# A change to a kernel

A Trainium2 kernel in raw Bass. Each change is traced through the code before it is run; then its result is given, and at the end why.

## The inputs

From the reference program:

~~~python
kernel_name = 'mk_gnn_preln_d2_gnn_r8_d6ea26'
~~~

The reference program's inputs, by name, type and shape:

~~~text
x: float32 [12500, 96]
src: int32 [400000]
dst: int32 [400000]
edge_attr_32: float32 [400000, 32]
edge_weight: float32 [400000]
L0_gnn_mW1: float32 [128, 96]
L0_gnn_mb1: float32 [96]
L0_gnn_mW2: float32 [96, 96]
L0_gnn_mb2: float32 [96]
L0_gnn_gW1: float32 [128, 96]
L0_gnn_gb1: float32 [96]
L0_gnn_gW2: float32 [96, 1]
L0_gnn_gb2: float32 [1]
L0_gnn_uW1: float32 [192, 96]
L0_gnn_ub1: float32 [96]
L0_gnn_uW2: float32 [96, 96]
L0_gnn_ub2: float32 [96]
L0_gnn_ln_g: float32 [96]
L0_gnn_ln_b: float32 [96]
L1_gnn_W0: float32 [96, 96]
L1_gnn_b0: float32 [96]
L1_gnn_W1: float32 [96, 96]
L1_gnn_b1: float32 [96]
L1_gnn_Wr0: float32 [96, 96]
L1_gnn_br0: float32 [96]
L1_gnn_Wr1: float32 [96, 96]
L1_gnn_br1: float32 [96]
~~~

## The kernel

This version passes the check below. Parts that the changes do not touch are left out, as marked.

~~~python
import contextlib
import concourse.bass as bass
import concourse.mybir as mybir
from concourse.alu_op_type import AluOpType as ALU
F32 = mybir.dt.float32
I32 = mybir.dt.int32
BF16 = mybir.dt.bfloat16
F16 = mybir.dt.float16
ACT = mybir.ActivationFunctionType
AX = mybir.AxisListType
N = 12500
E = 400000
D = 96
ED = 32
P = 128
EPS = 1e-5
TILES_PER_CHUNK = 7
CHUNK = P * TILES_PER_CHUNK
CHUNKS = -(-N // CHUNK)
NODES = CHUNKS * CHUNK
CF = TILES_PER_CHUNK * D
QUAD = 4
GROUP = 8
QUADS_PER_ITER = 4
GROUPS_PER_ITER = 2
TILES_PER_ITER = QUAD * QUADS_PER_ITER
ITERS = -(-E // (P * TILES_PER_ITER))
QUADS = ITERS * QUADS_PER_ITER
GROUPS = ITERS * GROUPS_PER_ITER
TILES = ITERS * TILES_PER_ITER
# ... lines 31 to 45 stand in the diff
PAD_GROUPS = -(-(EDGES - E) // (P * GROUP))
QUAD_SPARED = [min(QUAD - 1, max(0, PAD_TILES - QUAD * s)) for s in range(QUADS_PER_ITER)]
GROUP_SPARED = [min(GROUP - 1, max(0, PAD_TILES - GROUP * b)) for b in range(GROUPS_PER_ITER)]
# ... lines 49 to 53 left out
WIDTH = 20
# ... lines 55 to 60 left out
OCTETS = SIDE_TILES // OCTET
# ... lines 62 to 64 left out
STEP_TILES = max(STEP_SIZE) * GROUP
UNIT_STEPS = 4
UNIT_GROUPS = UNIT_STEPS // 2 * PAIR_GROUPS
MAIN_GROUPS = MAIN_TILES // GROUP
# ... lines 69 to 76 left out
BANK_BLOCKS = (24, 25, 24, 25)
BANK_FIRST = (0, 24, 49, 73)
# ... lines 79 to 81 left out
BANK_Z = tuple(b * FAN + (b >= HALF_BLOCKS) for b in BANK_FIRST)
# ... lines 83 to 98 left out
PASSES = 2 * (N // WINDOW + 1)
# ... lines 100 to 107 left out
BUILD_FROM = ITERS - OCTETS
OCTET_PAIRS = OCTETS // 2
SLICES = BUILD_FROM
SLICE = SIDE_TILES // SLICES
ALL_PREP = 35
UPD_ROWS = D + 3
def after(engine, semaphore, value):
    if not (isinstance(value, int) and value <= 0):
        engine.wait_ge(semaphore, value)
class Steps:
    def __init__(self, engine, semaphore, base):
        self.engine, self.semaphore, self.base, self.n = engine, semaphore, base, 0
    def did(self, instruction):
        self.n += 1
        return instruction.then_inc(self.semaphore, 1)
    def wait(self):
        self.engine.wait_ge(self.semaphore, self.base + self.n)
# ... lines 125 to 135 left out
def build(nc, io):
    ctx = contextlib.ExitStack()
    with ctx:
# ... lines 139 to 146 left out
        def sb_in(phase, name, shape, dt=F32):
            return phase.enter_context(nc.sbuf_tensor(name, shape, dt))
# ... lines 149 to 153 left out
        mix_scale = [dram(f"mix_scale{l}", [D, NODES]) for l in range(2)]
        mix_add = [dram(f"mix_add{l}", [D, NODES]) for l in range(2)]
        feat_src = dram("feat_src", [D, NODES])
        adjacency = [dram(f"adjacency{i}", [HALF_PIECES, P, OCTETS, PIECE_Z]) for i in range(2)]
        feat_keep = [dram(f"feat_keep{l}", [D, NODES]) for l in range(2)]
# ... lines 159 to 162 left out
        acc = sb("acc", [P, ACC])
        with contextlib.ExitStack() as edges_phase:
            rel = sb_in(edges_phase, "rel", [P, TILES])
            weight = sb_in(edges_phase, "weight", [P, TILES])
            attr = [sb_in(edges_phase, f"attr{b}", [P, 2 * P]) for b in range(GROUPS_PER_ITER)]
            w_attr = sb_in(edges_phase, "w_attr", [P, QUAD * H2])
            lim_g = sb_in(edges_phase, "lim_g", [GB, 8, 4])
            diag = sb_in(edges_phase, "diag", [GB, 5, GB])
# ... lines 171 to 176 stand in the diff
            w_src = sb_in(source_phase, "w_src", [D + 1, H2])
            centring = sb_in(source_phase, "centring", [D, D])
        with contextlib.ExitStack() as edges_phase:
            prod = sb_in(edges_phase, "prod", [P, QUAD, D])
            msg = [sb_in(edges_phase, f"msg{b}", [P, QUAD, ACC_ROWS]) for b in range(2)]
            hot = [sb_in(edges_phase, f"hot{b}", [P, QUAD, WINDOW]) for b in range(2)]
        with contextlib.ExitStack() as conv_phase:
            hot_own = [sb_in(conv_phase, f"conv_hot{b}", [P, GROUP * WINDOW]) for b in range(2)]
            feat_half = sb_in(conv_phase, "feat_half", [D, HALF])
        work_end = sb("work_end", [P, 1752])
        with contextlib.ExitStack() as conv_phase:
            ring = [sb_in(conv_phase, f"ring{i}", [P, UNIT_OCTETS, PIECE_Z]) for i in range(RING)]
            rows_more = sb_in(conv_phase, "rows_more", [P, GROUP * D])
            hot_more = sb_in(conv_phase, "hot_more", [P, GROUP * WINDOW])
        with contextlib.ExitStack() as edges_phase:
            side_res = sb_in(edges_phase, "side_res", [P, 5, SIDE_TILES], BF16)
            side_z = sb_in(edges_phase, "side_z", [P, SIDE_TILES], F16)
            with contextlib.ExitStack() as prep_phase:
                never = sb_in(prep_phase, "never", [P, MASKED])
                prep_i = [sb_in(prep_phase, f"prep_i{i}", [P, SLICE], I32) for i in range(3)]
                prep = [sb_in(prep_phase, f"prep{i}", [P, SLICE]) for i in range(13)]
                prep_rel = sb_in(prep_phase, "prep_rel", [P, SLICE])
            blocks = [sb_in(edges_phase, f"blocks{h}", [P, BLOCKS, OCTET_FANS]) for h in range(2)]
            y_first = [sb_in(edges_phase, f"one_hot_src0{t}", [P, 3, P], BF16) for t in range(QUAD)]
            z_s = [[None] + [sb_in(edges_phase, f"one_hot_dst{q}{t}", [P, 2 * Z_PAD], BF16) for t in range(1, QUAD)]
# ... lines 202 to 221 left out
        base_f = sb("base_f", [P, GROUPS])
        base_i = sb("base_i", [1, GROUPS], I32)
        first_base = sb("first_base", [P, GROUPS])
# ... lines 225 to 227 left out
        pass_f = sb("pass_f", [P, PASSES])
# ... lines 229 to 238 left out
        zero = sb("zero", [P, 1])
# ... lines 240 to 276 left out
        src_ids = [sb(f"src_ids{b}", [P, GROUP], I32) for b in range(GROUPS_PER_ITER)]
        hid = [hid_all[:, QUAD * H2 * s:QUAD * H2 * (s + 1)].rearrange("p (t f) -> p t f", f=H2)
               for s in range(QUADS_PER_ITER)]
        logit = [b[:, CF:CF + QUAD] for b in buf_h]
        gate_t = [b[:, CF + QUAD:CF + 2 * QUAD] for b in buf_h]
        count_i = hid_all[:, QUAD * H2 * 3:QUAD * H2 * 3 + 2 * Z_PAD].bitcast(I32)
        rows_own = [hid_all[:, GROUP * D * b:GROUP * D * (b + 1)] for b in range(3)]
        rows_of = [[rows_own[0], rows_own[1]],
                   [feat_space[0][:, 0:GROUP * D], feat_space[1][:, 0:GROUP * D], rows_own[2], rows_more[:, :]]]
        hots_of = [[hot_own[0][:, :], x_c[0][:, 0:GROUP * WINDOW]],
                   [hot_own[1][:, :], buf_h[1][:, 0:GROUP * WINDOW], buf_b[1][:, 0:GROUP * WINDOW], hot_more[:, :]]]
        conv_g = [[t.rearrange("p (t f) -> p t f", f=D) for t in step] for step in rows_of]
        conv_s = [[t.rearrange("p (t w) -> p t w", w=WINDOW) for t in step] for step in hots_of]
        streams = hid_all[:, 3 * GROUP * D:]
        conv_ids = [streams[:, STEP_TILES * j:STEP_TILES * (j + 1)].bitcast(I32) for j in range(2)]
        conv_rel = [streams[:, STEP_TILES * j:STEP_TILES * (j + 1)] for j in range(2, 4)]
        conv_wt = [streams[:, STEP_TILES * j:STEP_TILES * (j + 1)] for j in range(4, 6)]
        side_base = streams[0:1, 6 * STEP_TILES:6 * STEP_TILES + UNIT_QUADS].bitcast(I32)
# ... lines 295 to 297 left out
        dst_i = dst_f.bitcast(I32)
        lim = setup_edges[:, TILES:TILES + 2 * GROUPS].rearrange("p (m g) -> p m g", m=2)
        span = sb("span", [GB, 2])
        top = sb("top", [P, 2])
        top_i = sb("top_i", [P, 2], I32)
        pa = ps("pa", 1024)
        pb = ps("pb", 1024)
        sg = [ps("sg0", 512), ps("sg1", 512)]
# ... lines 306 to 312 stand in the diff
        gate_ps, own_ps = pa[0:D, 0:HALF], pa[0:D, 512:512 + HALF]
        side_ps = [px[0:D, 0:FANS], const[0:D, 0:FANS]]
        side_all_ps = px[:, 4 * D:4 * D + P]
# ... lines 316 to 318 left out
        s_setup = sem("setup_steps")
# ... lines 320 to 334 left out
        s_ids = [sem(f"ids_in{b}") for b in range(GROUPS_PER_ITER)]
        s_attr = [sem(f"attr_in{b}") for b in range(GROUPS_PER_ITER)]
        s_gath = [sem(f"gathered{s}") for s in range(QUADS_PER_ITER)]
# ... lines 338 to 345 left out
        s_seg = sem("segment_sums")
        s_acc = sem("accumulated")
        s_shift = sem("windows_moved")
# ... lines 349 to 388 left out
        tb = [{k: sem(f"table{l}_{k}") for k in ("mm", "scaled", "out")} for l in range(2)]
        cv = [{k: sem(f"conv{l}_{k}") for k in
# ... lines 391 to 398 left out
        cb = [{k: sem(f"comb{l}_{k}") for k in ("in0", "in1", "steps", "kept")} for l in range(2)]
# ... lines 400 to 438 left out
        def over_chunks(eng, body, begin=0):
            for c in range(begin, 2):
                body(c, c, 0)
            with eng.Fori(1, CHUNKS // 2 - 1) as pair:
                c = eng.snap(pair * 2)
# ... lines 444 to 447 left out
        def is_at(c, *chunks):
            return isinstance(c, int) and c in chunks
# ... lines 450 to 457 left out
        def wait_apart(eng, semaphore, value):
            eng.wait_ge(semaphore, value)
            if not isinstance(value, int):
                eng.sem_inc(s_passed, 1)
        def load_rounds(eng):
            return eng.value_load(rounds_i[0:1, 0:1], min_val=1, max_val=N // WINDOW + 1)
        def gathered(it, unit, spared):
            return it * (16 * unit) + 16 * (unit - spared)
        def gathers_back(pool, semaphores, counts, s_round):
            pool.inc_swdge_sem(semaphores, counts, mode="sub").then_inc(s_round, 1)
        def edge_pass(eng, rounds, iteration, round_end=None, part=None, round_start=None, alone=0, end=None):
            with eng.Fori(0, rounds) as r:
# ... lines 470 to 480 stand in the diff
                    for h in range(2):
                        o = eng.snap(w * 2 + h) if not isinstance(w, int) else w * 2 + h
# ... lines 483 to 495 stand in the diff
                    pair(w, False)
                pair(OCTET_PAIRS - 1, True)
                if round_end:
                    round_end(r)
        def load_passes(eng):
            eng.wait_ge(s_passes, 1)
            return eng.value_load(passes_i[0:1, 0:1], min_val=1, max_val=PASSES)
# ... lines 503 to 506 left out
        def rows_gathered(m, j, slot):
            return m * (16 * GROUP) + 16 * (GROUP - CONV_SPARED[group_of(j, slot)])
        def table_chunk(c, k=0, m=TILES_PER_CHUNK):
            return table_sb[:, bass.ds(c * CF + D * k, D * m)]
        def half_chunk(t, h):
            return t[:, bass.ds(h * HALF, HALF)]
        def whole_chunk(t, c):
            return t[:, bass.ds(c * CHUNK, CHUNK)]
        def transposes(src):
            for k in range(TILES_PER_CHUNK):
                last = nc.tensor.transpose(pa[0:D, 512 * (k // 4) + P * (k % 4):512 * (k // 4) + P * (k % 4 + 1)],
                                           src[:, k * D:(k + 1) * D], ident[:, :])
            return last
        @block.sync
        def _(sp):
# ... lines 522 to 536 left out
            rounds = load_rounds(sp)
# ... lines 538 to 552 left out
            def store_blocks(o, nb, h, i):
                if i == 0:
                    wait_apart(sp, s_evac, nb * PARTS + (PARTS + EVAC_CREDIT))
# ... lines 556 to 562 stand in the diff
                            wait_apart(sp, s_gath[s], gathered(it - 1, QUAD, QUAD_SPARED[s]))
                    sp.dma_start(src_ids[b][:, :], chunk(io["src"], it * 2 + b)).then_inc(s_ids[b], 16)
                    if not first:
                        sp.wait_ge(s_attr_mm, QUADS_PER_ITER * (n - 1) + 2 * b + 2)
                    sp.dma_start(attr[b][:, :], chunk(io["attr"], it * 2 + b)).then_inc(s_attr[b], 16)
                    if build:
                        o, nb, h, _ = build
                        if not (isinstance(o, int) and o < 2):
                            store_blocks(o - 2, nb - 2, h, b)
            def load_side_edges(c, done):
                cols = bass.ds(MAIN_TILES + c * SLICE, SLICE)
                sp.dma_start(prep_i[0][:, :], io["src_side"][:, bass.ds(c * SLICE, SLICE)]).then_inc(s_prep_in, 16)
                sp.dma_start(prep_i[1][:, :], io["dst"][:, cols]).then_inc(s_prep_in, 16)
                sp.dma_start(prep_i[2][:, :], io["dst"][0:1, cols].partition_broadcast(P)).then_inc(s_prep_in, 16)
            def keep_side_rel(c, done):
                wait_apart(sp, s_prep, done * ALL_PREP + ALL_PREP)
                sp.dma_start(rel_keep[:, bass.ds(MAIN_TILES + MASKED + c * SLICE, SLICE)],
# ... lines 580 to 582 left out
            def edges_end(r):
                o0 = sp.snap(r * OCTETS)
                for h in range(2):
                    for i in range(2):
                        store_blocks(OCTETS - 2 + h, o0 + (OCTETS - 2 + h), h, i)
# ... lines 588 to 629 left out
            for l in range(2):
# ... lines 631 to 634 left out
                def load_edges(j, k, late, u=0):
                    tile0, width = GROUP * group_of(k, 0, u), GROUP * STEP_SIZE[j]
                    sp.dma_start(conv_rel[j][:, 0:width],
                                 rel_keep[:, bass.ds(late * MAIN_TILES + tile0, width)]).then_inc(s_conv_edges[j], 16)
                    sp.dma_start(conv_wt[j][:, 0:width],
                                 io["weight"][:, bass.ds(late * SIDE_TILES + tile0, width)]).then_inc(s_conv_edges[j], 16)
# ... lines 641 to 646 left out
                def load_base(u, s=cv[l]):
                    sp.dma_start(side_base, io["side_base"][0:1, bass.ds(u * UNIT_QUADS, UNIT_QUADS)]).then_inc(s["base"], 16)
                def load_mix_half(h, s=mx, l=l):
                    sp.dma_start(feat_half[:, :], half_chunk(feat_keep[l], h)).then_inc(s["in"], 16)
                    sp.dma_start(dinv_c, dinv_halves[bass.ds(h, 1), :].partition_broadcast(D)).then_inc(s["in"], 16)
# ... lines 652 to 673 left out
                sp.sem_inc(cv[l]["acc"], ACC_CREDIT)
# ... lines 675 to 735 left out
        def _(pool):
            do = Steps(pool, s_pool_const, 0)
            for fill in (lambda: pool.memset(w_attr[:, :], 0.0),
# ... lines 739 to 742 left out
                         lambda: pool.iota(count_i, pattern=[[1, 2 * Z_PAD]], base=0, channel_multiplier=0),
                         lambda: pool.memset(h_t[0][D:D + 1, :], 1.0),
                         lambda: pool.memset(h_t[1][D:D + 1, :], 1.0),
                         lambda: pool.memset(hid[0][:, :, :], 0.0),
# ... lines 747 to 752 stand in the diff
            pool.memset(acc[:, :], 0.0).then_inc(s_acc0[0], 1)
            pool.wait_ge(s_acc0[0], 1)
            def inverse_root(i, out):
# ... lines 756 to 764 left out
            rounds = load_rounds(pool)
            for p in range(2):
                pool.wait_ge(s_h_out[p], 16 * (CHUNKS // 2))
                pool.wait_ge(s_feat_src[p], 16 * (CHUNKS // 2))
            pool.memset(never[:, :], NEVER).then_inc(s_never, 1)
# ... lines 770 to 776 stand in the diff
                    if not first:
                        wait_apart(pool, s_gated, QUADS_PER_ITER * (n - 1) + s + 1)
                    for t in range(QUAD_SPARED[s] if first else 0, QUAD):
                        j = QUAD * (s % 2) + t
                        pool.indirect_dma_start(
                            out=hid[s][:, t, :], out_offset=None, in_=src_rows,
# ... lines 783 to 789 stand in the diff
            def x_plus_b(c, p, pair):
                pool.wait_ge(s_up_in[p], 32 * pair + 32)
                pool.tensor_tensor(tiles(x_c[p][:, :]), tiles(x_c[p][:, :]), per_feature(ln_b[:, :]),
                                   ALU.add).then_inc(s_x_b, 1)
            def update(c, p, pair):
# ... lines 795 to 799 left out
                pool.tensor_copy(columns(acc, c, D), zero[0:D, :].to_broadcast([D, CHUNK])).then_inc(s_acc0[1], 1)
# ... lines 801 to 808 left out
            for l in range(2):
# ... lines 810 to 812 left out
                def gather_group(n, j, slot, spared, s=cv[l], l=l):
                    wait_apart(pool, s["seg"], n + (SEG_CREDIT - PAIR_GROUPS + 1))
                    for t in range(spared, GROUP):
                        col = GROUP * slot + t
                        pool.indirect_dma_start(
                            out=conv_g[j][slot][:, t, :], out_offset=None, in_=conv_rows[l],
                            in_offset=bass.IndirectOffsetOnAxis(ap=conv_ids[j][:, col:col + 1], axis=0),
# ... lines 820 to 828 left out
                with pool.Fori(0, passes) as p:
# ... lines 830 to 834 left out
                    wait_apart(pool, cv[l]["acc"], n0 + (MAIN_GROUPS + ACC_CREDIT))
# ... lines 836 to 838 left out
                if l == 0:
                    wait_apart(pool, s_round[1], passes + 1)
                    pool.sem_inc(s_round[2], 1)
                    with pool.Fori(0, CHUNKS) as c:
                        pool.wait_ge(cb[0]["steps"], COMB_STEPS * c + COMB_READ)
                        pool.tensor_copy(columns(acc, c, D), zero[0:D, :].to_broadcast([D, CHUNK])).then_inc(s_acc0[2], 1)
        @block.tensor
        def _(pe):
            pe.wait_ge(s_pool_const, POOL_CONSTANTS)
# ... lines 848 to 851 left out
            for m, bank in ((0, pa), (1, pb)):
                for q in range(4):
                    last = nc.tensor.transpose(bank[0:GB, P * q:P * (q + 1)],
                                               lim[:, m, GB * q:GB * (q + 1)], ident[:, :])
            last.then_inc(s_setup_pe, 1)
            pe.wait_ge(s_setup, 14)
            nc.tensor.matmul(sg[0][:, 0:GB], ones[0:GB, :], diag[:, 4, :], start=True, stop=True)
            for q in range(4):
                last = nc.tensor.matmul(sg[1][:, GB * q:GB * (q + 1)], ones[0:GB, :], diag[:, q, :],
                                        start=True, stop=True)
            last.then_inc(s_setup_pe, 1)
            pe.wait_ge(s_ready, 1)
            def products(c, p):
                pe.wait_ge(s_src_ht, 4 * c + 2)
                banks = [(table_slot, k, m, D + 1, w_src) for _, k, m in TABLE_SLOTS]
                banks += [(lambda k: node_slot(table_ps, k), k, m, D, centring) for k, m in NODE_SLOTS]
                for i, (slot, k0, m, rows, w) in enumerate(banks):
                    after(pe, s_src_ev, SRC_COPIES * (c - 1) + i + 1)
                    for k in range(k0, k0 + m):
                        last = nc.tensor.matmul(slot(k), tile_cols(h_t[p], k, rows), w[:, :], start=True, stop=True)
                    last.then_inc(s_src_mm, 1)
            def source(c, p, pair):
                pe.wait_ge(s_src_h, c + 1)
                after(pe, s_src_ht, 4 * c)
# ... lines 876 to 880 left out
            rounds = load_rounds(pe)
            pe.wait_ge(s_src_ev, SRC_COPIES * CHUNKS)
            def attr_product(n, s, free):
                if s % 2 == 0:
                    pe.wait_ge(s_attr[s // 2], 16 * n + 16)
                if free:
                    pe.wait_ge(s_added, QUADS_PER_ITER * n + s - 1)
                for h in range(2):
                    last = nc.tensor.matmul(
                        attr_ps[s % 2][:, 512 * h:512 * h + 2 * H2], attr[s // 2][:, P * (s % 2):P * (s % 2 + 1)],
                        w_attr[:, 2 * H2 * h:2 * H2 * (h + 1)], start=True, stop=True)
                last.then_inc(s_attr_mm, 1)
            def bank_free(i):
# ... lines 894 to 899 stand in the diff
                    side_off[0:1, :], engines=[mybir.EngineType.PE], min_val=0, max_val=LAST_PLACE,
                    skip_runtime_bounds_check_because="DVE has bounded them")
                return [(0, *places[0:QUAD - 1]), (0, *places[QUAD - 1:])]
            def build_part(i, nb, places):
# ... lines 904 to 907 left out
                m, first, z0 = BANK_BLOCKS[b], BANK_FIRST[b], BANK_Z[b]
                flat = part_bank[i % BANKS][:, 0:WIDTH * m]
                out = flat.rearrange("p (b w) -> p b w", w=WIDTH)
                wide = z_wide[q][:, WIDTH * first:WIDTH * (first + m)]
# ... lines 912 to 915 left out
                for t in range(1, QUAD):
                    for k in range(3):
                        op = nc.tensor.matmul(out[:, :, bass.ds(places[q][t], FAN)], y_s[q][t][:, k, :],
# ... lines 919 to 925 stand in the diff
                if first:
                    for s in range(3):
                        attr_product(n, s, s == 2)
                for s in range(QUADS_PER_ITER):
                    if s + 3 < QUADS_PER_ITER:
                        attr_product(n, s + 3, True)
                    elif not last:
                        attr_product(n + 1, s + 3 - QUADS_PER_ITER, True)
# ... lines 934 to 950 stand in the diff
                pe.wait_ge(s_feat_in[p], 16 * pair + 16)
                for i in range(2):
                    out = pb[0:D, 512 * i:512 * i + HALF]
                    nc.tensor.matmul(out, upd_top[:, :], feat_in[p][:, HALF * i:HALF * (i + 1)], start=True, stop=False)
                    last = nc.tensor.matmul(out, msg_upd[:, :], half_columns(acc, c, i, D + 1), start=False, stop=True)
                last.then_inc(s_up_u, 1)
            def new_h(c, p):
                pe.wait_ge(s_up_h, c + 1)
                after(pe, s_up_ht, 4 * c)
                transposes(q_c[p]).then_inc(s_up_t, 1)
            def table_rows(c, p, l):
                after(pe, tb[l]["scaled"], 2 * (c - l))
                for k in range(TILES_PER_CHUNK):
                    nodes = tile_cols(h_t[p], k, D) if l == 0 else node_cols(h_t[p], k, D)
                    last = nc.tensor.matmul(node_slot(rows_ps(l, p), k), nodes, conv_w[l][:, 0:D], start=True, stop=True)
                last.then_inc(tb[l]["mm"], 1)
            def update(c, p, pair):
# ... lines 968 to 970 left out
                for k in range(TILES_PER_CHUNK):
                    last = nc.tensor.matmul(node_slot(sg, k, D + 1), node_cols(u_t, k, UPD_ROWS), upd_w2[:, :],
                                            start=True, stop=True)
                last.then_inc(s_up_mm, 1)
# ... lines 975 to 989 left out
            for l in range(2):
                pe.wait_ge(tb[l]["scaled"], 2 * CHUNKS)
                def segment(k, j, m, slot, n0, u=0, s=cv[l]):
                    if slot == 0 and k >= 2:
                        pe.wait_ge(s["acc"], n0 + group_of(k - 1, ACC_CREDIT, u))
# ... lines 995 to 1042 left out
                def combine(c, p, pair, l=l):
# ... lines 1044 to 1046 left out
                    else:
                        pe.wait_ge(cb[1]["steps"], COMB_STEPS * c + COMB_STEPS)
                        after(pe, s_final, 2 * (c - 1))
                        for k in range(TILES_PER_CHUNK):
                            last = nc.tensor.transpose(node_slot(out_ps[p], k), node_cols(h_t[p], k, D), ident[0:D, 0:D])
                        last.then_inc(s_out_t, 1)
                over_chunks(pe, combine)
        @block.scalar
        def _(act):
            act.wait_ge(s_pool_const, POOL_CONSTANTS)
# ... lines 1057 to 1080 left out
            def source(c, p, pair):
                act.wait_ge(s_src_t, c + 1)
                after(act, s_src_mm, SRC_COPIES * (c - 1))
# ... lines 1084 to 1086 left out
            act.wait_ge(s_setup, SETUP_STEPS)
# ... lines 1088 to 1090 left out
            rounds = load_rounds(act)
            def gelu(n, s):
                act.wait_ge(s_added, QUADS_PER_ITER * n + s + 1)
                flat = hid[s][:, :, :].rearrange("p t f -> p (t f)")
                nc.scalar.activation(flat, flat, ACT.Gelu).then_inc(s_gelu, 1)
            def tanh(n, s, free):
                act.wait_ge(s_dotted, QUADS_PER_ITER * n + s + 1)
                if free:
                    act.wait_ge(s_gated, QUADS_PER_ITER * n + s - 1)
                nc.scalar.activation(gate_t[s % 2][:, :], logit[s % 2][:, :], ACT.Tanh,
                                     bias=gate_b2_half[:, 0:1], scale=0.5).then_inc(s_tanh, 1)
            def weigh(n, s):
                act.wait_ge(s_gcol, QUADS_PER_ITER * n + s + 1)
                m = msg[s % 2]
# ... lines 1105 to 1107 left out
            def keep_part(i, nb, h, w):
# ... lines 1109 to 1111 left out
                act.wait_ge(s_built, nb * PARTS + (i + 1 + BUILT_CREDIT))
                m, first = BANK_BLOCKS[b], BANK_FIRST[b]
                nc.scalar.activation(
# ... lines 1115 to 1121 stand in the diff
                    tanh(n, 0, False)
                for s in range(QUADS_PER_ITER):
                    weigh(n, s)
                    if build:
                        keep_part(2 * s, *build[1:])
                    if s + 1 < QUADS_PER_ITER:
                        tanh(n, s + 1, not (first and s == 0))
                    elif not last:
                        tanh(n + 1, 0, True)
                    if s + 2 < QUADS_PER_ITER:
                        gelu(n, s + 2)
                    elif not last:
                        gelu(n + 1, s + 2 - QUADS_PER_ITER)
                    if build:
                        keep_part(2 * s + 1, *build[1:])
# ... lines 1137 to 1143 left out
            act.wait_ge(s_never, 1)
            act.dma_start(rel_keep[:, MAIN_TILES:MAIN_TILES + MASKED], never[:, :]).then_inc(s_rel_out, 16)
            def prepared(c, done):
# ... lines 1147 to 1153 stand in the diff
                after(act, s_up_mm, c)
                for i in range(2):
                    nc.scalar.activation(u_t[0:D, HALF * i:HALF * (i + 1)], pb[0:D, 512 * i:512 * i + HALF],
                                         ACT.Gelu, bias=upd_b1[:, 0:1]).then_inc(s_up_g, 1)
                nc.scalar.activation(u_t[GATE_ROW:ACC_ROWS, :], acc[GATE_ROW:ACC_ROWS, bass.ds(c * CHUNK, CHUNK)],
                                     ACT.Copy).then_inc(s_up_g, 1)
            def new_h(c, p, pair):
                act.wait_ge(s_up_t, c + 1)
                after(act, tb[0]["mm"], c - 1)
# ... lines 1163 to 1179 left out
            for l in range(2):
                act.wait_ge(tb[l]["scaled"], 2 * CHUNKS)
                if l == 0:
                    for h in range(2):
                        act.wait_ge(s_block_out[h], rounds * (32 * OCTET_PAIRS) + 32)
# ... lines 1185 to 1234 left out
        def _(dve):
# ... lines 1236 to 1266 left out
            do = Steps(dve, s_setup, 0)
# ... lines 1268 to 1270 left out
            by_group = rel[:, :].rearrange("p (g t) -> p g t", t=GROUP)
            do.did(v.tensor_reduce(lim[:, 0, :], by_group, AX.X, ALU.min))
            do.did(v.tensor_reduce(lim[:, 1, :], by_group, AX.X, ALU.max))
            padded = rel[:, 0:PAD_GROUPS * GROUP]
            masked = dst_f[:, 0:PAD_GROUPS * GROUP]
            do.did(v.scalar_tensor_tensor(out=masked, in0=padded, scalar=float(N), in1=padded,
                                          op0=ALU.is_lt, op1=ALU.mult))
            do.wait()
            do.did(v.tensor_reduce(lim[:, 1, 0:PAD_GROUPS], masked.rearrange("p (g t) -> p g t", t=GROUP),
                                   AX.X, ALU.max))
            source(0, 0, 0)
            dve.wait_ge(s_setup_pe, 2)
            do.did(v.tensor_reduce(lim_g[:, 0, :], pa[0:GB, 0:512].rearrange("g (q p) -> g q p", p=P), AX.X, ALU.min))
            do.did(v.tensor_reduce(lim_g[:, 1, :], pb[0:GB, 0:512].rearrange("g (q p) -> g q p", p=P), AX.X, ALU.max))
            do.wait()
            do.did(v.tensor_tensor(lim_g[:, 2, :], lim_g[:, 1, :], lim_g[:, 0, :], ALU.subtract))
            do.wait()
            do.did(v.tensor_reduce(span[:, 0:1], lim_g[:, 2, :], AX.X, ALU.max))
            dve.wait_ge(s_pool_const, POOL_CONSTANTS)
            for q in range(4):
                do.did(v.tensor_scalar(diag[:, q, :], ident[0:GB, 0:GB], lim_g[:, 0, q:q + 1], None, ALU.mult))
            do.wait()
            do.did(v.tensor_scalar(diag[:, 4, :], ident[0:GB, 0:GB], span[:, 0:1], None, ALU.mult))
            dve.wait_ge(s_setup_pe, 3)
# ... lines 1295 to 1301 stand in the diff
            do.did(v.tensor_scalar(top_i[:, 1:2], top_i[:, 0:1], WINDOW_LOG2, None, ALU.arith_shift_right))
            do.wait()
            do.did(v.tensor_scalar(rounds_i[:, :], top_i[:, 1:2], 1, None, ALU.add))
            do.did(v.tensor_scalar(centring[:, :], ident[0:D, 0:D], -1.0 / D, None, ALU.add))
            dve.wait_ge(s_weights, 16 * WEIGHT_LOADS)
            do.wait()
            assert do.n == SETUP_STEPS
# ... lines 1309 to 1321 stand in the diff
                if flag is not None:
                    do.did(v.tensor_scalar(side_flag[:, :], flag, 0.0, None, ALU.is_equal))
                do.wait()
                do.did(v.tensor_copy(base_i[:, :], base_f[0:1, :]))
                do.wait()
            do = Steps(dve, s_counts, 0)
            do.did(v.tensor_copy(iota_f[:, :], count_i[:, 0:WINDOW]))
            do.did(v.tensor_copy(iota_lo[:, :], count_i[:, 0:P]))
            do.did(v.tensor_scalar(pass_f[:, :], count_i[:, 0:PASSES], float(WINDOW), None, ALU.mult))
# ... lines 1331 to 1333 left out
            for i0 in range(0, WIDE_Z, 2 * Z_PAD):
                i1 = min(i0 + 2 * Z_PAD, WIDE_Z)
                do.did(v.tensor_scalar(iota_wide[:, i0:i1], count_i[:, 0:i1 - i0], float(i0), None, ALU.add))
# ... lines 1337 to 1339 left out
            rounds = load_rounds(dve)
            v.tensor_tensor(by_group, by_group, first_base[:, :].unsqueeze(2).to_broadcast([P, GROUPS, GROUP]),
                            ALU.subtract).then_inc(s_window, 1)
            dve.wait_ge(s_window, 1)
            v.tensor_reduce(w2_mean[:, 0:1], upd_w2[:, 0:D], AX.X, ALU.add).then_inc(s_w2, 1)
# ... lines 1345 to 1347 left out
            v.tensor_tensor(upd_w2[:, 0:D], upd_w2[:, 0:D], w2_mean[:, 1:2].to_broadcast([UPD_ROWS, D]),
# ... lines 1349 to 1351 left out
            def dst_quad(it, s):
                return rel[:, bass.ds(it * TILES_PER_ITER + QUAD * s, QUAD)].unsqueeze(2).to_broadcast([P, QUAD, WINDOW])
            def add(it, n, s):
                i = QUADS_PER_ITER * n + s
                dve.wait_ge(s_gath[s], gathered(it, QUAD, QUAD_SPARED[s]))
# ... lines 1357 to 1360 left out
            def dot(n, s, first):
# ... lines 1362 to 1365 left out
                v.tensor_tensor(prod[:, :, :], hid[s][:, :, D:H2],
                                gate_w2_now.unsqueeze(1).to_broadcast([P, QUAD, D]), ALU.mult).then_inc(s_prod, 1)
                dve.wait_ge(s_prod, i + 1)
                v.tensor_reduce(logit[s % 2][:, :], prod[:, :, :], AX.X, ALU.add).then_inc(s_dotted, 1)
            def gate(it, n, s, free):
                i = QUADS_PER_ITER * n + s
                m = msg[s % 2]
                if free:
                    dve.wait_ge(s_seg, i - 1)
                v.tensor_tensor(hot[s % 2][:, :, :], iota.unsqueeze(1).to_broadcast([P, QUAD, WINDOW]),
                                dst_quad(it, s), ALU.is_equal)
                v.tensor_copy(m[:, :, DEG_ROW], weight[:, bass.ds(it * TILES_PER_ITER + QUAD * s, QUAD)])
                dve.wait_ge(s_tanh, i + 1)
                v.tensor_scalar(m[:, :, GATE_ROW], gate_t[s % 2][:, :], 0.5, 0.5, ALU.mult, ALU.add).then_inc(s_gcol, 1)
            def pick_sides(o, nb):
                cols = bass.ds(o * OCTET, OCTET)
# ... lines 1382 to 1386 left out
            def spread_sides(q, t0, nb):
# ... lines 1388 to 1391 left out
                for t in (t0, t0 + 1):
# ... lines 1393 to 1395 left out
                    else:
                        v.tensor_scalar(z_s[q][t][:, :], iota_z[:, :], place, None, ALU.is_equal)
                    v.scalar_tensor_tensor(out=y_s[q][t][:, :, :], in0=iota_lo[:, :].unsqueeze(1).to_broadcast([P, 3, P]),
# ... lines 1399 to 1407 stand in the diff
                    dot(n, 0, True)
                for s in range(QUADS_PER_ITER):
# ... lines 1410 to 1419 stand in the diff
                        spread_sides(0, 2 * (s - 2), ahead[1])
                    if s + 1 < QUADS_PER_ITER:
                        dot(n, s + 1, False)
                    elif not last:
                        dot(n + 1, 0, False)
                    if s + 2 < QUADS_PER_ITER:
# ... lines 1426 to 1435 stand in the diff
                return ap.rearrange("p (q t) -> p q t", t=QUAD)
            def side_part(f, c):
                return side_res[:, f, bass.ds(c * SLICE, SLICE)]
            def side_edges(c, done):
                do = Steps(dve, s_prep, done * ALL_PREP)
                cols = bass.ds(MAIN_TILES + c * SLICE, SLICE)
                w_out = [side_part(1 + k, c) for k in range(3)]
                quad_base = by_quad(base_e)[:, :, 0:1].to_broadcast([P, SLICE // QUAD, QUAD])
# ... lines 1444 to 1451 left out
                do.did(v.tensor_tensor(by_quad(dl), by_quad(dst_e), quad_base, ALU.subtract))
                do.did(v.tensor_tensor(by_quad(off), by_quad(base_e), quad_base, ALU.subtract))
                do.did(v.tensor_tensor(rest, weight[:, cols], w_out[0], ALU.subtract))
                do.wait()
                do.did(v.tensor_scalar(q_a, q_a, ROUNDER, None, ALU.add))
                do.did(v.tensor_scalar(off, off, 0.0, float(LAST_PLACE), ALU.max, ALU.min))
# ... lines 1458 to 1460 left out
                do.did(v.tensor_tensor(dl, dl, off, ALU.subtract))
                do.did(v.tensor_tensor(w_out[2], rest, w_out[1], ALU.subtract))
                do.did(v.tensor_copy(side_part(4, c), off))
                do.wait()
                do.did(v.scalar_tensor_tensor(out=k_a, in0=q_a, scalar=-float(TILES_PER_CHUNK), in1=src_f,
# ... lines 1466 to 1528 left out
            dve.wait_ge(s_prep_out, rounds * (16 * SLICES) + 16)
# ... lines 1530 to 1602 left out
            for l in range(2):
# ... lines 1604 to 1607 left out
                def spread_group(n, j, slot, s=cv[l]):
                    dve.wait_ge(s["seg"], n + (SEG_CREDIT - PAIR_GROUPS + 1))
                    cols = slice(GROUP * slot, GROUP * (slot + 1))
                    v.tensor_tensor(conv_s[j][slot], iota_now[:, :].unsqueeze(1).to_broadcast([P, GROUP, WINDOW]),
                                    conv_rel[j][:, cols].unsqueeze(2).to_broadcast([P, GROUP, WINDOW]),
                                    ALU.is_equal).then_inc(s["hot"], 1)
                    dve.wait_ge(s["hot"], n + 1)
# ... lines 1615 to 1621 left out
                def add_group(k, j, slot, n0, late, chained, u=0, s=cv[l]):
                    g = group_of(k, slot, u)
                    start = dve.value_load(base_i[0:1, bass.ds(late * LATE_GROUPS + g, 1)], min_val=0, max_val=NODES)
                    window = acc[0:D, bass.ds(start, WINDOW)]
                    dve.wait_ge(s["acc"], n0 + g + ACC_CREDIT)
                    after(dve, s_chain, chained)
                    dve.wait_ge(s["seg"], n0 + group_of(k, STEP_SIZE[j], u) + SEG_CREDIT)
                    v.tensor_tensor(window, window, sg[j][0:D, WINDOW * slot:WINDOW * (slot + 1)],
                                    ALU.add).then_inc(s["acc"], 1)
                def add_side(t0, t1, nu, groups, s=cv[l]):
# ... lines 1632 to 1634 left out
                    _, starts = nc.values_load_multi_w_load_instructions(
                        side_base[0:1, t0:t1], engines=[mybir.EngineType.DVE], min_val=0, max_val=N - 1,
                        skip_runtime_bounds_check_because="they are destinations of edges, and so nodes")
                    dve.wait_ge(s["out"], nu + (1 + OUT_CREDIT))
                    dve.wait_ge(s["acc"], groups + ACC_CREDIT)
                    for t, start in zip(range(t0, t1), starts):
                        window = acc[0:D, bass.ds(start, WIDTH)]
                        after(dve, s_chain, t)
                        v.tensor_tensor(window, window, side_out[:, WIDTH * t:WIDTH * (t + 1)], ALU.add).then_inc(s_chain, 1)
# ... lines 1644 to 1683 left out
                    place_windows(Steps(dve, cv[l]["shift"], p * 4), iota_now[:, :], pass_shift[:, bass.ds(p, 1)],
                                  pass_f[:, bass.ds(p, 1)])
# ... lines 1686 to 1739 left out
def kernel(x, src, dst, edge_attr_32, edge_weight, **w):
# ... lines 1741 to 1783 left out
    for name, a in arrays.items():
        a = np.ascontiguousarray(a)
        in_map["in_" + name] = a
        io[name] = nc.dram_tensor("in_" + name, a.shape, mybir.dt.from_np(a.dtype), kind="ExternalInput").ap()
    io["out"] = nc.dram_tensor("out_nodes", [CHUNKS, P, CF], F32, kind="ExternalOutput").ap()
# ... lines 1789 to 1791 left out
~~~

## The check

Each version is built for the chip and then run in the instruction-level simulator with its race detector on. The run must end, and the outputs must be finite and agree with the reference within bounds. A version can fail by a data race, a semaphore race, a deadlock, NaN or inf, wrong values, a read of memory that it has not written, or a refusal by the build. The simulator fills memory that was never written with NaN and refuses most reads of bytes that still belong to an earlier tile.

## Change 1, to the kernel above

~~~diff
--- before.py
+++ after.py
@@ -31,15 +31,20 @@
 EDGES = TILES * P
 WINDOW = 64
 WINDOW_LOG2 = 6
-ACC = NODES + WINDOW
+SPAN_ITERS = 2
+SPANS = ITERS // SPAN_ITERS
+SPAN_GROUPS = GROUPS // SPANS
+LAST_OFFSET = 96
+SPAN = LAST_OFFSET + WINDOW
+ACC = N + SPAN
 GATE_ROW = D
 DEG_ROW = D + 1
 ACC_ROWS = D + 2
 H2 = 2 * D
 GB = GROUPS // 4
 WEIGHT_LOADS = 17 + QUAD
-SETUP_STEPS = 21
-POOL_CONSTANTS = 12
+SETUP_STEPS = 28
+POOL_CONSTANTS = 13
 COUNT_COPIES = 10
 MIX_STEPS = 6
 PAD_TILES = (EDGES - E) // P
@@ -171,6 +176,11 @@
             msg_w2_t = sb_in(edges_phase, "msg_w2_t", [D, D + 1])
             upd_bottom = sb_in(edges_phase, "upd_bottom", [D, D])
             iota_z = sb_in(edges_phase, "iota_z", [P, 2 * Z_PAD], F16)
+            span_base = sb_in(edges_phase, "span_base", [P, SPANS])
+            span_now = sb_in(edges_phase, "span_now", [1, SPANS])
+            span_i = sb_in(edges_phase, "span_i", [1, SPANS], I32)
+            offset_i = sb_in(edges_phase, "offset_i", [1, GROUPS], I32)
+            nothing = sb_in(edges_phase, "nothing", [P, ACC_ROWS])
         table_sb = sb("table_sb", [P, BLOCKS * D])
         with contextlib.ExitStack() as source_phase:
             s_c0 = sb_in(source_phase, "s_c0", [P, TILES_PER_CHUNK * H2])
@@ -306,7 +316,7 @@
         bd = ps("bd", 1024)
         px, const = bd[:, 0:512], bd[:, 512:1024]
         iota, gate_w2_now = iota_now[:, :], gate_w2[:, :]
-        sums = [sg[0][:, WINDOW * g:WINDOW * (g + 1)] for g in range(GROUPS_PER_ITER)]
+        sums = sg[0][0:ACC_ROWS, 0:SPAN]
         part_bank = [px, const, sg[1]]
         attr_ps = [pa, pb]
         table_ps = [px[:, 0:4 * D], const[:, WINDOW + D:WINDOW + 4 * D]]
@@ -470,11 +480,12 @@
                 n0 = eng.snap(r * ITERS)
                 o0 = eng.snap(r * OCTETS)
                 w0 = eng.snap(r * OCTET_PAIRS)
+                s0 = eng.snap(r * SPANS)
                 def prepare(c, ahead):
                     done = eng.snap(r * SLICES + c)
                     if part:
                         part(c, done)
-                    iteration(c, n0 + c, isinstance(c, int) and c == 0, False, None, ahead)
+                    iteration(c, n0 + c, c == 0, False, None, ahead, c % SPAN_ITERS, s0 + c // SPAN_ITERS)
                     if end:
                         end(c, done)
                 def pair(w, final):
@@ -483,13 +494,12 @@
                         last = final and h == 1
                         it = o + BUILD_FROM
                         iteration(it, n0 + it, False, last, (o, eng.snap(o0 + o), h, eng.snap(w0 + w)),
-                                  None if last else (o + 1, eng.snap(o0 + o + 1)))
+                                  None if last else (o + 1, eng.snap(o0 + o + 1)), h,
+                                  eng.snap(s0 + w + BUILD_FROM // SPAN_ITERS))
                 if round_start:
                     round_start(r)
-                prepare(0, None)
-                with eng.Fori(1, SLICES - 1) as c:
-                    prepare(c, None)
-                prepare(SLICES - 1, (0, o0))
+                for c in range(SLICES):
+                    prepare(c, (0, o0) if c == SLICES - 1 else None)
                 for w in range(alone):
                     pair(w, False)
                 with eng.Fori(alone, OCTET_PAIRS - 1) as w:
@@ -556,7 +566,7 @@
                 kept = blocks[h][:, :, :].rearrange("p (i c b) z -> p i c (b z)", i=2, c=HALF_PIECES)
                 sp.dma_start(adjacency[i][:, :, bass.ds(o, 1), :].rearrange("c p q z -> p c (q z)"),
                              kept[:, i, :, :]).then_inc(s_block_out[h], 16)
-            def edges(it, n, first, last, build, ahead):
+            def edges(it, n, first, last, build, ahead, half, span):
                 for b in range(GROUPS_PER_ITER):
                     if not first:
                         for s in (2 * b, 2 * b + 1):
@@ -747,6 +757,7 @@
                          lambda: pool.memset(hid[1][:, :, :], 0.0),
                          lambda: pool.memset(hid[2][:, :, :], 0.0),
                          lambda: pool.memset(zero[:, :], 0.0),
+                         lambda: pool.memset(nothing[:, :], 0.0),
                          lambda: pool.memset(neg_half[:, :], -0.5)):
                 do.did(fill())
                 do.wait()
@@ -770,7 +781,7 @@
             pool.wait_ge(s_counts, COUNT_COPIES)
             for p in range(2):
                 pool.wait_ge(s_table_out[p], 16 * (CHUNKS // 2))
-            def gather(it, n, first, last, build, ahead):
+            def gather(it, n, first, last, build, ahead, half, span):
                 for s in range(QUADS_PER_ITER):
                     if s % 2 == 0:
                         wait_apart(pool, s_ids[s // 2], 16 * n + 16)
@@ -783,7 +794,7 @@
                             in_offset=bass.IndirectOffsetOnAxis(ap=src_ids[s // 2][:, j:j + 1], axis=0),
                         ).then_inc(s_gath[s], 16)
             def gather_end(r):
-                wait_apart(pool, s_acc, r * GROUPS + GROUPS)
+                wait_apart(pool, s_acc, r * SPANS + SPANS)
                 gathers_back(pool, s_gath, [gathered(ITERS - 1, QUAD, less) for less in QUAD_SPARED], s_round[0])
             pool.sem_inc(s_round[0], 1)
             edge_pass(pool, rounds, gather, gather_end)
@@ -894,6 +905,11 @@
                 if i >= BANKS:
                     return i - BANKS + 1
                 return max(j for j in range(PARTS) if j % BANKS == i) + 1 - PARTS
+            def load_offsets(it):
+                _, offsets = nc.values_load_multi_w_load_instructions(
+                    offset_i[0:1, bass.ds(it * GROUPS_PER_ITER, GROUPS_PER_ITER)], engines=[mybir.EngineType.PE],
+                    min_val=0, max_val=LAST_OFFSET, skip_runtime_bounds_check_because="DVE has bounded them")
+                return offsets
             def load_places(nb):
                 wait_apart(pe, s_pick, nb + 1)
                 _, places = nc.values_load_multi_w_load_instructions(
@@ -919,7 +935,8 @@
                                               z_s[q][t][:, z0:z0 + FAN * m].rearrange("p (b d) -> p b d", d=FAN),
                                               start=False, stop=(t == QUAD - 1 and k == 2))
                 op.then_inc(s_built, 1)
-            def edges(it, n, first, last, build, ahead):
+            def edges(it, n, first, last, build, ahead, half, span):
+                offset = load_offsets(it)
                 if build:
                     nb = build[1]
                     places = load_places(nb)
@@ -934,17 +951,19 @@
                     if build:
                         build_part(2 * s, nb, places)
                     pe.wait_ge(s_gated, QUADS_PER_ITER * n + s + 1)
-                    if s % 2 == 0 and not (first and s == 0):
-                        pe.wait_ge(s_acc, GROUPS_PER_ITER * n + s // 2)
+                    if half == 0 and s == 0:
+                        if not first:
+                            pe.wait_ge(s_acc, span)
+                        nc.tensor.matmul(sums, nothing[:, :], first_base[:, 0:SPAN], start=True, stop=False)
                     for t in range(QUAD):
-                        op = nc.tensor.matmul(sums[s // 2][0:ACC_ROWS, :], msg[s % 2][:, t, :],
-                                              hot[s % 2][:, t, :], start=(s % 2 == 0 and t == 0),
-                                              stop=(s % 2 == 1 and t == QUAD - 1))
+                        op = nc.tensor.matmul(sg[0][0:ACC_ROWS, bass.ds(offset[s // 2], WINDOW)], msg[s % 2][:, t, :],
+                                              hot[s % 2][:, t, :], start=False,
+                                              stop=(half == SPAN_ITERS - 1 and s == QUADS_PER_ITER - 1 and t == QUAD - 1))
                     op.then_inc(s_seg, 1)
                     if build:
                         build_part(2 * s + 1, nb, places)
             def edges_end(r):
-                pe.wait_ge(s_acc, r * GROUPS + GROUPS)
+                pe.wait_ge(s_acc, r * SPANS + SPANS)
                 pe.wait_ge(s_evac, r * (PARTS * OCTETS) + (PARTS * OCTETS + EVAC_CREDIT))
             edge_pass(pe, rounds, edges, edges_end)
             def hidden(c, p, pair):
@@ -1115,7 +1134,7 @@
                     blocks[h][:, first:first + m, WIDTH * q:WIDTH * (q + 1)],
                     part_bank[i % BANKS][:, 0:WIDTH * m].rearrange("p (b w) -> p b w", w=WIDTH),
                     ACT.Copy).then_inc(s_evac, 1)
-            def edges(it, n, first, last, build, ahead):
+            def edges(it, n, first, last, build, ahead, half, span):
                 if first:
                     gelu(n, 0)
                     gelu(n, 1)
@@ -1147,7 +1166,7 @@
                 act.wait_ge(s_prep, done * ALL_PREP + ALL_PREP)
                 act.wait_ge(s_prep_out, done * 16 + 32)
             act.wait_ge(s_rel_out, 32)
-            edge_pass(act, rounds, edges, lambda r: act.wait_ge(s_acc, r * GROUPS + GROUPS),
+            edge_pass(act, rounds, edges, lambda r: act.wait_ge(s_acc, r * SPANS + SPANS),
                       end=prepared)
             def hidden(c):
                 act.wait_ge(s_up_u, c + 1)
@@ -1295,7 +1314,22 @@
             do.did(v.tensor_reduce(top[:, 0:1], sg[0][:, 0:GB], AX.X, ALU.max))
             do.did(v.tensor_copy(first_base[:, :], sg[1][:, 0:GROUPS]))
             do.wait()
-            do.did(v.tensor_scalar(top[:, 1:2], top[:, 0:1], 0.0, None, ALU.max))
+            do.did(v.tensor_reduce(span_base[:, :], first_base[:, :].rearrange("p (s g) -> p s g", g=SPAN_GROUPS),
+                                   AX.X, ALU.min))
+            do.wait()
+            by_span = span_base[:, :].unsqueeze(2).to_broadcast([P, SPANS, SPAN_GROUPS])
+            in_spans = [t.rearrange("p (s g) -> p s g", g=SPAN_GROUPS) for t in (base_f[:, :], first_base[:, :])]
+            do.did(v.tensor_tensor(in_spans[0], in_spans[1], by_span, ALU.subtract))
+            do.wait()
+            do.did(v.tensor_scalar(offset_i[:, :], base_f[0:1, :], float(LAST_OFFSET), None, ALU.min))
+            do.did(v.tensor_scalar(base_f[:, :], base_f[:, :], -float(LAST_OFFSET), 0.0, ALU.add, ALU.max))
+            do.wait()
+            do.did(v.tensor_reduce(top[:, 1:2], base_f[:, :], AX.X, ALU.max))
+            do.did(v.tensor_tensor(first_base[:, :], first_base[:, :], base_f[:, :], ALU.subtract))
+            do.wait()
+            do.did(v.tensor_tensor(top[:, 0:1], top[:, 0:1], top[:, 1:2], ALU.add))
+            do.wait()
+            do.did(v.tensor_scalar(top[:, 1:2], top[:, 0:1], 0.0, float(N), ALU.max, ALU.min))
             do.wait()
             do.did(v.tensor_copy(top_i[:, 0:1], top[:, 1:2]))
             do.wait()
@@ -1309,13 +1343,6 @@
             dve.sem_inc(s_ready, 1)
             over_chunks(dve, source, begin=1)
             new_source(CHUNKS - 1, (CHUNKS - 1) % 2)
-            def add_window(it, n, g, rows, first, s_sum, value, s_done):
-                start = dve.value_load(base_i[0:1, bass.ds(it * GROUPS_PER_ITER + g, 1)], min_val=0, max_val=NODES)
-                window = acc[0:rows, bass.ds(start, WINDOW)]
-                if not first:
-                    dve.wait_ge(s_done, GROUPS_PER_ITER * n + g)
-                dve.wait_ge(s_sum, value)
-                v.tensor_tensor(window, window, sums[g][0:rows, :], ALU.add).then_inc(s_done, 1)
             def place_windows(do, slots, shift, flag):
                 do.did(v.tensor_scalar(slots, iota_f[:, :], shift, None, ALU.add))
                 do.did(v.tensor_scalar(base_f[:, :], first_base[:, :], shift, float(N), ALU.add, ALU.min))
@@ -1399,9 +1426,13 @@
                                            scalar=side_now[:, 0, QUAD * q + t:QUAD * q + t + 1],
                                            in1=side_now[:, 1:4, QUAD * q + t].unsqueeze(2).to_broadcast([P, 3, P]),
                                            op0=ALU.is_equal, op1=ALU.mult).then_inc(s_yz, 1)
-            def window_sum(it, n, g, first):
-                add_window(it, n, g, ACC_ROWS, first, s_seg, QUADS_PER_ITER * n + 2 * g + 2, s_acc)
-            def edges(it, n, first, last, build, ahead):
+            def span_sum(it, n, span):
+                start = dve.value_load(span_i[0:1, bass.ds(it // SPAN_ITERS, 1)], min_val=0, max_val=N)
+                total = acc[0:ACC_ROWS, bass.ds(start, SPAN)]
+                after(dve, s_acc, span)
+                dve.wait_ge(s_seg, QUADS_PER_ITER * (n + SPAN_ITERS))
+                v.tensor_tensor(total, total, sums, ALU.add).then_inc(s_acc, 1)
+            def edges(it, n, first, last, build, ahead, half, span):
                 if first:
                     add(it, n, 0)
                     add(it, n, 1)
@@ -1410,10 +1441,6 @@
                     if s == 2 and ahead:
                         pick_sides(*ahead)
                     gate(it, n, s, not (first and s < 2))
-                    if s == 0 and not first:
-                        window_sum(it - 1, n - 1, 1, False)
-                    if s == 2:
-                        window_sum(it, n, 0, first)
                     if s < 2 and build:
                         spread_sides(1, 2 * s, build[1])
                     if s >= 2 and ahead:
@@ -1426,10 +1453,18 @@
                         add(it, n, s + 2)
                     elif not last:
                         add(it + 1, n + 1, s + 2 - QUADS_PER_ITER)
+                    if s == 0 and half == 0 and not first:
+                        span_sum(it - SPAN_ITERS, n - SPAN_ITERS, span - 1)
                 if last:
-                    window_sum(it, n, 1, False)
+                    span_sum(it - (SPAN_ITERS - 1), n - (SPAN_ITERS - 1), span)
             def edges_start(r):
-                place_windows(Steps(dve, s_shift, r * 3), iota, pass_f[:, bass.ds(r, 1)], None)
+                do = Steps(dve, s_shift, r * 5)
+                shift = pass_f[:, bass.ds(r, 1)]
+                place_windows(do, iota, shift, None)
+                do.did(v.tensor_scalar(span_now[:, :], span_base[0:1, :], shift[0:1, :], float(N), ALU.add, ALU.min))
+                do.wait()
+                do.did(v.tensor_copy(span_i[:, :], span_now[:, :]))
+                do.wait()
                 wait_apart(dve, s_round[0], r + 1)
             src_f, dst_e, base_e, q_a, q_b, k_a, low, dl, ok, rest, k_b, c_a, off = (t[:, :] for t in prep)
             def by_quad(ap):
~~~

### Trace

1. Hunks in order.
 - Constants: SPAN_ITERS=2, SPANS, SPAN_GROUPS, LAST_OFFSET=96, SPAN=160, ACC=N+SPAN, SETUP_STEPS 21→28, POOL_CONSTANTS 12→13.
 - SBUF: `span_base`, `span_now`, `span_i`, `offset_i`, `nothing`, all in the first edges phase.
 - PSUM: `sums` becomes one 98×160 region of `sg[0]`.
 - `edge_pass`: passes `half` and `span`, and unrolls the prepare loop.
 - SP and Pool: signatures, the memset of `nothing`, and `s_acc` counted per span.
 - PE: `load_offsets`, a zeroing matmul, and segment matmuls at a register offset with start=False.
 - ACT: signature and end wait.
 - DVE setup: span bases, offsets, lowered `first_base`, new `top`.
 - DVE loop: `add_window`/`window_sum` removed, `span_sum` added, `edges_start` extended.

2. Numbers. ITERS = ceil(400000/2048) = 196, GROUPS = 392, TILES = 3136, SPANS = 98, SPAN_GROUPS = 4, GB = 98. The edge padding is 1408 edges, so PAD_TILES = 11 and PAD_GROUPS = 2. CHUNKS = 14 and NODES = 12544. ACC goes from 12608 to 12660 columns. `span_i` is at most 12500, and 12500+160 = 12660, the exact end. Conv windows end at most at 12544+64 = 12608, inside the tensor.

3. Counters. One setup step is removed and eight are added (two reduces, the subtract, `offset_i`, the excess, `first_base`, the sum, the clamp): 21+7 = 28. The PE wait for 14 lies before them and keeps its meaning. One memset is added, giving 13. `s_shift` moves from 3 to 5 steps per round: two for `span_now` and `span_i`. Each has its increment and wait.

4. Does the zeroing matmul read defined data? `nothing` is [128,98] and `first_base[:, 0:160]` is [128,160], both fp32; the output is 98×160, 640 bytes per partition, one bank. PE waits on POOL_CONSTANTS and `s_ready`, and DVE raises `s_ready` after its final `do.wait()`. 0 times a finite value is 0. It clears the bits of the bank and sets them on columns 0–159, so every later start=False matmul at offset ≤96 (end ≤160) adds, as the Trainium skill's PSUM page describes. `offset_i` is covered by the same `s_ready`.

5. Can PE overwrite `sg[0]` while DVE reads it? `span_sum` for span k waits `s_seg >= QUADS_PER_ITER * (n + 2)`: 8 for span 0, 16 for span 1, 784 for span 97 of round 0. The next zeroing matmul waits `s_acc >= span`, met only by that sum. At a round start `first` skips the wait, but `edges_end` has already waited for `r * SPANS + SPANS`. Consecutive sums share 160-column regions of `acc`, and `after(dve, s_acc, span)` orders them.

6. Is there a cycle? DVE, in iteration n'=2 at s=0, runs gate, dot(n',1), add(n',2), then the sum waiting `s_seg >= 8`. PE reaches 8 after attr_product(2,2), which needs `s_added >= 9`. DVE made adds 8 and 9 (quads 0 and 1 of n'=2) in iteration 1, so the count is 10. add(2,2) needs that attr product, already issued. PE then holds quad 8 for `s_acc >= 1`; its attr_product(2,3) needs `s_added >= 10`, satisfied. ACT's gelu of quad 9 was issued in iteration 1. During building, part 0 precedes the hold and part 1 follows it; the printed lines give DVE's sum no dependence on part 1. No cycle appears. The waits inside `spread_sides` are left out.

7. Placement. The first phase ends before `table_sb` (98·96·4 = 37632 bytes, taking BLOCKS as the sum of BANK_BLOCKS) reuses its space. Its contents are 12544·2 + 2048 + 3072 + 128 + 1960 + 388 + 384 = 33068, plus `iota_z` = 4·Z_PAD bytes, plus the new 392·4 + 1568 = 3136. This stays inside if Z_PAD ≤ 357, alignment aside. Z_PAD is left out, so an overlap of `nothing` with `prod` cannot be decided.

8. The in-place write of `base_f` follows `offset_i`, which reads it, without a wait. Both are DVE instructions, and the Trainium skill's VectorE page has the next operation start only after the pipe empties, so the earlier read is finished. The following step waits.

9. Unrolling: c is a Python int, so `c == 0` and `c % 2` are static. BUILD_FROM = 196 − OCTETS is even when OCTETS is even, so `half = h` fits the building part. Register use may grow with the number of slices; no printed limit decides it.

10. Is the new `top` right for padding groups? `masked` is `(padded < N) * padded` over the first two groups, which makes sense only if padding destinations are ≥ N. The spared gathers (QUAD_SPARED = 3,3,3,0 in the first iteration) put the 11 padding tiles at the front. Group 0 is tiles 0–7, all padding. Its minimum, taken from unmasked `rel`, is therefore ≥ 12500, so `first_base[0] >= 12500`.

11. Before the change this cost nothing: the masked maximum 0 minus that minimum is negative, so group 0 dropped out of `span`, and `base_f` was clamped to N. Now span 0 covers groups 0–3 and group 1 holds real early edges, so with destinations ordered from low nodes `span_base[0]` is near 0. Group 0's `base_f` is near 12500 and its excess is near 12404. `tensor_reduce(top[:, 1:2], base_f[:, :], AX.X, ALU.max)` takes the maximum over all groups, group 0 included. Then `top[:, 0:1] + top[:, 1:2]` is about 12404 plus a small spread, clamped to at most 12500. Shifted right by 6 it is at least 193, and `rounds_i` is about 194–196.

12. Are the extra rounds harmless to values? For real groups `rel` is small, so one-hots in late rounds are zero. Group 0's padding matches around round 193 at column 96+12404 = 12500, outside the real nodes. Values stay correct, but the edge pass of 196 iterations with thousands of gathers runs nearly 200 times instead of a few. The conv passes probably follow, as `first_base` also shifts `rel`; their count is left out. That length points to a run that does not finish in its time.

13. Weighing. The synchronisation, accumulation bits and bounds close. The finding is the excess of the all-padding group entering the round count; it rests on the padding value implied by the mask. The placement of `nothing` is an open secondary risk. Forecast: the run most likely times out; if the hidden padding avoids the excess, the version would pass.

Verdict before the run: it deadlocks (chance of passing: 40 in 100).

### Result

The version failed with a data race.

~~~text
RaceCondition: Single-core race (core 0)
WRITE(base_f) without proper synchronization with prior op READ(base_f) which is DVE instruction #25, but this WRITE is only synchronized with DVE instructions through #24.
Prior Instruction I-11127 : DVE TensorScalarPtr wait:S[setup_steps]>=18 out=[dt.int32@offset_i_set:[[392, 1], [1, 392]]] in=[dt.float32@base_f_set:[[392, 1], [1, 392]], 96] op0=AluOpType.min reverse0=False op1=AluOpType.bypass reverse1=False apply_transpose=False is_tensor_scalar_addr=False is_scalar_tensor_tensor=False is_tensor_tensor_scan=False negate_second_output=False  update:S[setup_steps]++1
Current Instruction I-11128 : DVE TensorScalarPtr out=[dt.float32@base_f_set:[[392, 128], [1, 392]]] in=[dt.float32@base_f_set:[[392, 128], [1, 392]], -96, 0] op0=AluOpType.add reverse0=False op1=AluOpType.max reverse1=False apply_transpose=False is_tensor_scalar_addr=False is_scalar_tensor_tensor=False is_tensor_tensor_scan=False negate_second_output=False  update:S[setup_steps]++1
~~~

## Trying a fix

The message names two DVE setup instructions. The prior one, #25, waits for setup_steps at 18 and reads row 0 of base_f to make offset_i with a min against 96. The current one has no wait and overwrites all of base_f with add -96 and max 0, covered only through #24. These are the two adjacent `do.did` lines that the change added after the subtract into `in_spans[0]`. Step 8 saw this pair and cleared it by the pipeline drain, but a start gap is no completion wait. A repair can supply a wait on the increment of the offset_i step before base_f is rewritten. A `do.wait()` between the lines does so, adds no step and keeps both results. The other printed in-place steps added to setup already follow a wait.

~~~diff
--- before.py
+++ after.py
@@ -1323,4 +1323,5 @@
             do.wait()
             do.did(v.tensor_scalar(offset_i[:, :], base_f[0:1, :], float(LAST_OFFSET), None, ALU.min))
+            do.wait()
             do.did(v.tensor_scalar(base_f[:, :], base_f[:, :], -float(LAST_OFFSET), 0.0, ALU.add, ALU.max))
             do.wait()
~~~

The wait requires setup_steps at 19, which the offset_i step itself supplies, so the overwrite of base_f comes after the read. The wait adds no increment: SETUP_STEPS stays 28, and no cycle arises. Two risks that the early stop may have hidden remain: the all-padding group's excess raising the round count, as steps 10 to 12 argue, and an overlap of the enlarged edge storage. Both rest on left-out lines, so passing is somewhat more likely than not. Chance of passing: 60 in 100.

The patched version failed with a data race.

~~~text
RaceCondition: Single-core race (core 0)
READ(nothing) without proper synchronization with prior op WRITE(prod) which is DVE instruction #188, but this READ is only synchronized with DVE instructions through #187.
Prior Instruction I-11459 : DVE TensorTensor wait:S[gate_logits]>=R[DVE_tmp_11440] out=[dt.float32@prod_set:[[384, 128], [1, 384]]] in=[dt.float32@hid_set+864:[[3072, 128], [192, 4], [1, 96]], dt.float32@gate_w2_set:[[96, 128], [0, 4], [1, 96]]] op=AluOpType.mult  update:S[gate_products]++1
Current Instruction I-4492 :  PE Matmult wait:S[gated]>=R[PE_tmp_4481] out=[dt.float32@sg0_set:[[512, 98], [1, 160]]] in=[dt.float32@first_base_set:[[392, 128], [1, 160]], dt.float32@nothing_set:[[98, 128], [1, 98]]] start_tensor_calc=True stop_tensor_calc=False tile_size=(128, 128) tile_position=(0, 0) 
~~~

### A second try, on top of the first

The first fault is gone; a second one that it hid now shows. The zeroing matmul reads `nothing` while DVE #188, the product into `prod` behind gate_logits, is covered only through #187. These are different tensors, so the message means shared bytes. `nothing` is the last of five tensors added to a phase whose space `table_sb` reuses before `prod` is placed. Step 7 gives 33068 + 4·Z_PAD + 3136 bytes against 37632. `count_i` fits hid_all, so Z_PAD is at most 384, and the tail past 37632 lies within the 392 bytes of `nothing`. A wait would keep overwritten data; the repair must supply zeros elsewhere. `zero`, broadcast as moving operand, needs no room. Likewise mended: group 0, all padding, is kept out of the maximum excess, which likely inflated `rounds_i` (steps 10 to 12).

~~~diff
--- before.py
+++ after.py
@@ -45,5 +45,5 @@
 WEIGHT_LOADS = 17 + QUAD
 SETUP_STEPS = 28
-POOL_CONSTANTS = 13
+POOL_CONSTANTS = 12
 COUNT_COPIES = 10
 MIX_STEPS = 6
@@ -181,5 +181,4 @@
             span_i = sb_in(edges_phase, "span_i", [1, SPANS], I32)
             offset_i = sb_in(edges_phase, "offset_i", [1, GROUPS], I32)
-            nothing = sb_in(edges_phase, "nothing", [P, ACC_ROWS])
         table_sb = sb("table_sb", [P, BLOCKS * D])
         with contextlib.ExitStack() as source_phase:
@@ -758,5 +757,4 @@
                          lambda: pool.memset(hid[2][:, :, :], 0.0),
                          lambda: pool.memset(zero[:, :], 0.0),
-                         lambda: pool.memset(nothing[:, :], 0.0),
                          lambda: pool.memset(neg_half[:, :], -0.5)):
                 do.did(fill())
@@ -955,5 +953,6 @@
                         if not first:
                             pe.wait_ge(s_acc, span)
-                        nc.tensor.matmul(sums, nothing[:, :], first_base[:, 0:SPAN], start=True, stop=False)
+                        nc.tensor.matmul(sums, first_base[:, 0:ACC_ROWS], zero[:, :].to_broadcast([P, SPAN]),
+                                         start=True, stop=False)
                     for t in range(QUAD):
                         op = nc.tensor.matmul(sg[0][0:ACC_ROWS, bass.ds(offset[s // 2], WINDOW)], msg[s % 2][:, t, :],
@@ -1326,5 +1325,5 @@
             do.did(v.tensor_scalar(base_f[:, :], base_f[:, :], -float(LAST_OFFSET), 0.0, ALU.add, ALU.max))
             do.wait()
-            do.did(v.tensor_reduce(top[:, 1:2], base_f[:, :], AX.X, ALU.max))
+            do.did(v.tensor_reduce(top[:, 1:2], base_f[:, PAD_TILES // GROUP:GROUPS], AX.X, ALU.max))
             do.did(v.tensor_tensor(first_base[:, :], first_base[:, :], base_f[:, :], ALU.subtract))
             do.wait()
~~~

The matmul now reads only `first_base` and `zero`, both kept outside the phases and ready before s_ready. Finite values times zero give zeros over the same 98×160 region. Without `nothing`, the phase ends by 37472 bytes even with padding to 32, so the other four tensors fit; POOL_CONSTANTS returns to 12. The risks are a matmul that refuses a step of zero, and a left-out conv pass that reacts to the lowered bases. Passing is more likely than not. Chance of passing: 68 in 100.

The patched version passed the check.

The pass confirms the wait before `base_f` is rewritten and the removal of `nothing`; the patched version was not run on a chip. Both checker faults are cured, with the 160-column sums kept. No run tested the `PAD_TILES // GROUP` slice alone, and it rests on a padding value inferred from the mask, so it is not proven.

## Why change 1 failed

The deciding rule comes from the first message: the checker does not accept DVE program order as ordering an overwrite after an earlier DVE read. `did` only increments; only `do.wait()` waits. Before the change, the printed setup lines neither read nor wrote `base_f`, so the pair did not exist.

The second run adds the rule of placement: a tensor of a closed phase keeps its bytes only until a later one placed there is written. The bytes of a tensor that every span reads must not be written through a later tensor before the last of those reads. A wait before the read would leave the products stored over the zeros.

Harm from the first fault on a chip is not settled. The Trainium skill's VectorE page says a semaphore-free read after write goes stale, but measures no write after read. Its sentence that the next operation waits for the pipe to empty is qualified: one that is not held starts earlier. Both instructions start in quadrant 0, so the printed held model gives no reason for a hold.

The trace in hindsight. Step 8 reached the exact pair and closed it wrongly: "the next operation start only after the pipe empties, so the earlier read is finished." It omitted the page's qualification for instructions that are not held and its warning that the DRAIN is no visibility fence. The code showed the gap: every other dependent setup write in that hunk has `do.wait()` before it. Step 13 carried the error on with "The synchronisation, accumulation bits and bounds close", and the verdict named a deadlock although step 6 had found no cycle.

Step 7 named the second fault, `nothing` over `prod`, but left it undecided and step 13 ranked it as secondary. The first try's run showed the overlap. Step 4 is false for the same reason: it took `nothing` to hold zeros at every zeroing matmul on the strength of the early waits, but the store into `prod` replaces some of those bytes later.

Steps 10 to 12 argued the excess of the padding group, and step 13 ranked it first. Their arithmetic fits the code, but it rests on padding values that are inferred, not printed. The forecast timeout was not seen: the first race is in the setup, the second stopped the run at a zeroing matmul, and the patched version leaves group 0 out of the maximum.

To carry over. When a chain gains a DVE write, in place or not, look for an earlier DVE read of the same bytes whose completion no semaphore wait or explicit drain covers yet, and require such a wait or an explicit drain between them even when both are adjacent on that engine. The engine's pipeline flush is not a wait for this checker. When a phase gains a tensor, add up its bytes against what later reuses the space, and bound a left-out size from other printed uses.
